# A change to a kernel

A Trainium2 kernel in Tile for eight cores. Each change is traced through the code before it is run; then its result is given, and at the end why.

## The inputs

From the reference program:

~~~python
kernel_name = 'mk_prb_d2_jaxref_r8_1bbb47'
~~~

The reference program's inputs, by name, type and shape, before any split over the cores:

~~~text
L0_attn_x: bfloat16 [2, 1024, 256]
L0_attn_Wq: bfloat16 [256, 256]
L0_attn_bq: bfloat16 [256]
L0_attn_Wk: bfloat16 [256, 64]
L0_attn_bk: bfloat16 [64]
L0_attn_Wv: bfloat16 [256, 64]
L0_attn_bv: bfloat16 [64]
L0_attn_Wo: bfloat16 [256, 256]
L0_attn_bo: bfloat16 [256]
L0_ffn_w_gating: bfloat16 [2, 256, 1024]
L0_ffn_w_linear: bfloat16 [1024, 256]
L1_attn_wq: bfloat16 [256, 256]
L1_attn_wk: bfloat16 [256, 256]
L1_attn_wv: bfloat16 [256, 256]
L1_attn_wo: bfloat16 [256, 256]
L1_attn_inv_freq: bfloat16 [8]
L1_ffn_w_gate_up: bfloat16 [2048, 256]
L1_ffn_w_proj: bfloat16 [256, 1024]
~~~

## The kernel

This version passes the check below. Parts that the changes do not touch are left out, as marked.

~~~python
import math
import ml_dtypes
import numpy as np
import concourse.bass as bass
from concourse import mybir
BF = mybir.dt.bfloat16
F32 = mybir.dt.float32
I32 = mybir.dt.int32
I16 = mybir.dt.int16
ALU = mybir.AluOpType
ACTF = mybir.ActivationFunctionType
AX = mybir.AxisListType
ALLC = ("core_a", "core_b", "hbm")
SHIFTROW = -56.0
BIG = 2.0 ** 100
NPAIR = 9
def input_shard_spec():
    return {
        "L0_attn_x": ("core_a", None, None),
        "L0_ffn_w_gating": (None, None, ALLC),
        "L0_ffn_w_linear": (ALLC, None),
        "L1_ffn_w_gate_up": (ALLC, None),
        "L1_ffn_w_proj": (None, ALLC),
        "L1_attn_wq": (ALLC, None),
        "L1_attn_wk": (ALLC, None),
        "L1_attn_wv": (ALLC, None),
        "L1_attn_wo": (ALLC, None),
    }
def _pair_block(j, i):
    return j - i if i <= j else i - j - 1
# ... lines 31 to 46 left out
def kernel(tc, ins, outs):
# ... lines 48 to 55 left out
    slot = np.arange(128) % 8
    onehot = (slot[None, :] == np.arange(8)[:, None]).astype(np.float32)
    msk = np.zeros((128, 706), np.float32)
    for j in range(4):
        msk[32 * j:32 * j + 8, 0:128] = onehot
        msk[32 * j:32 * j + 8, 128:640] = np.tile(-BIG * (1.0 - onehot), (1, 4))
# ... lines 62 to 66 left out
    wo_scr = nc.dram_tensor("wo_scr", [256, 256], BF)
    qkv_scr = [nc.dram_tensor("qkv_scr%d" % w, [256, 256], BF) for w in range(3)]
# ... lines 69 to 72 left out
    def ind(pj, i):
        return (pj * (-1) + (i + 7)) >> 3
    def block(pj, i):
        if i == 0:
            return pj
        if i >= 4:
            return pj * (-1) + (i - 1)
        t = ind(pj, i)
        return (pj + (-i)) + t * (pj * (-2) + (2 * i - 1))
    from contextlib import ExitStack
    with ExitStack() as es:
        sb = es.enter_context(tc.tile_pool(name="sb", bufs=1))
        wk_pool = es.enter_context(tc.tile_pool(name="wk", bufs=2))
        pP = es.enter_context(tc.tile_pool(name="pP", bufs=14))
        ps = es.enter_context(tc.tile_pool(name="ps", bufs=1, space=bass.MemoryType.PSUM))
        ET = mybir.EngineType
        es.enter_context(tc.manual_schedule(engines={ET.PE, ET.Activation, ET.DVE, ET.Pool}))
        def st_tile(shape, dt=F32, name="st"):
            return ps.tile(shape, dt, tag="st", bufs=3, name=name)
        def mm_tile(shape, dt=F32, name="mm"):
            return ps.tile(shape, dt, tag="mm", bufs=1, name=name)
        V = nc.vector
        S = nc.scalar
        G = nc.gpsimd
        PE = nc.tensor
        xs = sb.tile([128, NPAIR, 256], BF, name="xs")
        xin = ins["L0_attn_x"]
        def load_x(eng, pj, i):
            b = block(pj, i)
            if not isinstance(b, int):
                b = b.with_bounds(min_val=0, max_val=7)
            eng.dma_start(out=xs[:, i, :], in_=xin[0, bass.ds(b * 128, 128), :])
        tab = sb.tile([128, NPAIR, 18], F32, name="tab")
        cstt = sb.tile([128, 256], BF, name="cstt")
        wkv = sb.tile([128, 2, 128], BF, name="wkv")
        wq = sb.tile([128, 2, 256], BF, name="wq")
        brow = sb.tile([128, 640], BF, name="brow")
        wo = sb.tile([128, 2, 256], BF, name="wo")
        raw0 = sb.tile([128, 768], BF, name="raw0")
        raw1 = sb.tile([128, 768], BF, name="raw1")
        raw2 = sb.tile([128, 256], BF, name="raw2")
        epst = sb.tile([128, 1], F32, name="epst")
        V.memset(epst[:], 1e-5)
        dum = sb.tile([128, 4], F32, name="dum")
        S.activation(dum[:, 0:1], epst[:], ACTF.Sqrt)
        mhalf = sb.tile([128, 4], F32, name="mhalf")
        kpad = sb.tile([128, NPAIR, 8, 32], BF, name="kpad")
        S.memzero(brow[:])
        S.memzero(kpad[:, 1:8].rearrange("p a b d -> p (a b d)"))
        WQE = nc.gpsimd
# ... lines 123 to 125 left out
        WQE.dma_start(out=wq[:], in_=ins["L0_attn_Wq"].rearrange("(c p) n -> p c n", p=128))
        bias = lambda nm, o, n: nc.sync.dma_start(out=brow[0:1, o:o + n], in_=ins[nm][:].unsqueeze(0))
        load_x(nc.sync, pid_s, 0)
        load_x(nc.scalar, pid_a, 8)
# ... lines 130 to 141 left out
        G.dma_start(out=raw0[:, 512:768], in_=ins["L0_ffn_w_linear"][:, :])
# ... lines 143 to 148 left out
        nc.sync.dma_start(out=wo[:], in_=ins["L0_attn_Wo"].rearrange("(c p) n -> p c n", p=128))
        nc.sync.dma_start(out=brow[0:1, 384:640], in_=ins["L0_attn_bo"][:].unsqueeze(0))
        mskt = sb.tile([128, 706], BF, name="mskt")
        nc.sync.dma_start(out=mskt[:], in_=msk_d[:, :])
        ident = cstt[:, 0:128]
        tri = cstt[:, 128:256]
        ones = sb.tile([128, 128], BF, name="ones")
        V.memset(ones[:], 0.0)
        V.memset(ones[0:1, :], 1.0)
        zrow = sb.tile([1, 128], BF, name="zrow")
        V.memset(zrow[:], 0.0)
        onec = sb.tile([128, 1], BF, name="onec")
        V.memset(onec[:], 1.0)
        qpad = sb.tile([128, 2, 8, 4, 32], BF, name="qpad")
# ... lines 163 to 168 left out
        mv = sb.tile([128, NPAIR, 2], F32, name="mv")
        rstd = sb.tile([128, NPAIR], F32, name="rstd")
        nmr = sb.tile([128, NPAIR], F32, name="nmr")
        xn = sb.tile([128, NPAIR, 256], BF, name="xn")
        xnT = sb.tile([128, NPAIR, 2, 128], BF, name="xnT")
        qT = sb.tile([128, 2, 2, 4, 128], BF, name="qT")
        kT = sb.tile([128, NPAIR, 2, 128], BF, name="kT")
        vab = sb.tile([128, NPAIR, 8, 18], BF, name="vab")
        qsel = sb.tile([128, 3, 2, 4, 128], BF, name="qsel")
        mA = tab[:, :, 16:17]
        mB = tab[:, :, 17:18]
        def stats(t):
            st6 = wk_pool.tile([128, 6], F32, tag="st6", bufs=4, name="st6")
            V.bn_stats(st6[:], xs[:, t, :])
            V.bn_aggr(mv[:, t, :], st6[:])
        def pool_rsqrt(dst, var, n, add):
            a = wk_pool.tile([128, n], F32, tag="nwa", name="nwa")
            G.tensor_scalar(out=a[:], in0=var, scalar1=1.0, scalar2=add, op0=ALU.mult, op1=ALU.add)
            G.tensor_tensor(out=dst, in0=a[:], in1=mhalf[:, 0:n], op=ALU.pow)
        def xnorm(eng, t, dst=None):
            eng.tensor_scalar(out=xn[:, t, :] if dst is None else dst, in0=xs[:, t, :], scalar1=mv[:, t, 0:1], scalar2=rstd[:, t:t + 1], op0=ALU.subtract, op1=ALU.mult)
        def swap_rope(src, tabs, dst, shape, tagp):
            t1 = wk_pool.tile([128] + shape, F32, tag=tagp + "1", name="t1")
            t2 = wk_pool.tile([128] + shape, F32, tag=tagp + "2", name="t2")
            V.tensor_tensor(out=t1[:], in0=src, in1=tabs(0, 8, 1), op=ALU.mult)
            ix = (slice(None),) * len(shape)
            for e in range(2):
                V.tensor_tensor(out=t2[ix + (slice(e, None, 2),)], in0=src[ix + (slice(1 - e, None, 2),)], in1=tabs(8 + e, 16, 2), op=ALU.mult)
            V.tensor_tensor(out=dst, in0=t1[:], in1=t2[:], op=ALU.add)
        def kv_mm(pk, a, t):
            for kc in range(2):
                PE.matmul(pk[:, a, 0:128], lhsT=xnT[:, t, kc, :], rhs=wkv[:, kc, :], start=(kc == 0), stop=False)
            PE.matmul(pk[:, a, 0:128], lhsT=ones[:], rhs=brow[:, 0:128], start=False, stop=True)
        def sl(t0, T, step):
            return slice(t0, t0 + (T - 1) * step + 1, step)
        def k_side(pk, t0, T, step):
            ts = sl(t0, T, step)
            kv = pk[:, 0:T, 0:64].rearrange("p t (h d) -> p t h d", d=8)
            swap_rope(kv, lambda a, b, st: tab[:, ts, a:b:st].unsqueeze(2).to_broadcast([128, T, 8, (b - a + st - 1) // st]), kpad[:, ts, :, 0:8], [T, 8, 8], "rk%d" % T)
        def v_side(pk, t0, T, step, halves):
            ts = sl(t0, T, step)
            vv = pk[:, 0:T, 64:128].rearrange("p t (h d) -> p t h d", d=8)
            if "A" in halves:
                V.tensor_tensor(out=vab[:, ts, :, 0:8], in0=vv, in1=mA[:, ts].unsqueeze(2).to_broadcast([128, T, 8, 8]), op=ALU.mult)
            if "B" in halves:
                V.tensor_tensor(out=vab[:, ts, :, 9:17], in0=vv, in1=mB[:, ts].unsqueeze(2).to_broadcast([128, T, 8, 8]), op=ALU.mult)
        def k_tr(ptk, a, t):
            for s in range(2):
                PE.transpose(ptk[:, a, s, :], kpad[:, t, 4 * s:4 * s + 4, :].rearrange("p j d -> p (j d)"), ident)
        pay0 = sb.tile([128, 768], BF, name="pay0")
        pay1 = sb.tile([128, 1024], BF, name="pay1")
        gat0 = sb.tile([128, 8, 768], BF, name="gat0")
        gat1 = sb.tile([128, 8, 1024], BF, name="gat1")
        def weights0_a():
            e = sb.tile([128, 768], BF, name="w8e")
            V.tensor_scalar(out=e[:].bitcast(I16), in0=raw0[:].bitcast(I16), scalar1=0x7F80, scalar2=None, op0=ALU.bitwise_and)
            V.tensor_scalar(out=e[:], in0=e[:], scalar1=float(2.0 ** -6), scalar2=1.5 * 2.0 ** 4, op0=ALU.max, op1=ALU.mult)
            w0[0] = e
        def weights0_b():
            e = w0[0]
            t = sb.tile([128, 768], BF, name="w8t")
            G.tensor_tensor(out=t[:], in0=raw0[:], in1=e[:], op=ALU.add)
            rs67()
            G.tensor_tensor(out=pay0[:], in0=t[:], in1=e[:], op=ALU.subtract)
            G.tensor_scalar(out=pay0[:, 512:768], in0=pay0[:, 512:768], scalar1=0.5, scalar2=1.0, op0=ALU.mult, op1=ALU.mult)
        own = (0, 8)
        for t in own:
            stats(t)
            S.activation(rstd[:, t:t + 1], mv[:, t, 1:2], ACTF.Sqrt, bias=epst[:])
        pt2 = mm_tile([128, 2, 2, 128], BF, name="pt2")
        for a, t in enumerate(own):
            V.reciprocal(rstd[:, t:t + 1], rstd[:, t:t + 1])
# ... lines 241 to 243 left out
        V.tensor_copy(out=xnT[:, 0], in_=pt2[:, 0])
        S.copy(out=xnT[:, 8], in_=pt2[:, 1])
        S.activation(dum[:, 1:2], epst[:], ACTF.Exp)
        stats(4)
        stats(5)
        pool_rsqrt(rstd[:, 4:6], mv[:, 4:6, 1], 2, 1e-5)
        xnorm(G, 4)
        xnorm(G, 5)
        G.tensor_copy(out=vab[:, :, :, 8], in_=mA.to_broadcast([128, NPAIR, 8]))
        G.tensor_copy(out=vab[:, :, :, 17], in_=mB.to_broadcast([128, NPAIR, 8]))
        ffi = []
        xf = wk_pool.tile([128, 2, 256], F32, tag="xf", bufs=1, name="xf")
# ... lines 256 to 258 left out
        bqp = brow[:, 128:384].rearrange("p (s j g d) -> p s g j d", s=2, j=4, g=4)
        pa = [st_tile([128, 2, 512], F32, name="pa%d" % c) for c in range(2)]
        def q_mm(c):
            for s in range(2):
                o = pa[c][:, 1, 128 * s:128 * s + 128].rearrange("p (g j d) -> p g j d", g=4, j=4)
                for kc in range(2):
                    PE.matmul(o, lhsT=xnT[:, own[c], kc, :], rhs=wqp[:, kc, s], start=(kc == 0), stop=False)
                PE.matmul(o, lhsT=ones[:], rhs=bqp[:, s], start=False, stop=True)
        def kv_own(c):
            for kc in range(2):
                PE.matmul(pa[c][:, 0, 0:128], lhsT=xnT[:, own[c], kc, :], rhs=wkv[:, kc, :], start=(kc == 0), stop=False)
            PE.matmul(pa[c][:, 0, 0:128], lhsT=ones[:], rhs=brow[:, 0:128], start=False, stop=True)
        def q_rope(c, s0, n):
            swap_rope(pa[c][:, 1, 128 * s0:128 * s0 + 128 * n].rearrange("p (x d) -> p x d", d=8), lambda a, b, st: tab[:, own[c], a:b:st].unsqueeze(1).to_broadcast([128, 16 * n, (b - a + st - 1) // st]),
                      qpad[:, c, 4 * s0:4 * s0 + 4 * n, :, 0:8].rearrange("p x j d -> p (x j) d"), [16 * n, 8], "rq%d" % n)
        def k_own(c):
            kv = pa[c][:, 0, 0:64].rearrange("p (h d) -> p h d", d=8)
            swap_rope(kv, lambda x, y, st: tab[:, own[c], x:y:st].unsqueeze(1).to_broadcast([128, 8, (y - x + st - 1) // st]), kpad[:, own[c], :, 0:8], [8, 8], "rko")
        def v_own(c):
            V.tensor_tensor(out=vab[:, own[c], :, 9 * c:9 * c + 8], in0=pa[c][:, 0, 64:128].rearrange("p (h d) -> p h d", d=8), in1=(mB if c else mA)[:, own[c]].unsqueeze(1).to_broadcast([128, 8, 8]), op=ALU.mult)
        def q_tr(ptq, c, s0, n):
            for x in range(4 * s0, 4 * s0 + 4 * n):
                PE.transpose(ptq[:, x, :], qpad[:, c, x].rearrange("p j d -> p (j d)"), ident)
# ... lines 282 to 287 left out
        ptk0 = ps.tile([128, 2, 128], BF, tag="acc", name="ptk0")
        k_tr(ptk0[:].unsqueeze(1), 0, 0)
        q_rope(0, 0, 1)
        ptq0 = mm_tile([128, 8, 128], BF, name="ptq0")
        q_tr(ptq0, 0, 0, 1)
        S.copy(out=kT[:, 0], in_=ptk0[:])
# ... lines 294 to 296 left out
        def own8a():
            q_tr(ptq0, 0, 1, 1)
            k_own(1)
            ptk8 = ps.tile([128, 2, 128], BF, tag="acc", name="ptk8")
            k_tr(ptk8[:].unsqueeze(1), 0, 8)
            q_rope(1, 0, 2)
            v_own(1)
            V.tensor_copy(out=qT[:, 0, 1], in_=ptq0[:, 4:8])
            V.tensor_copy(out=kT[:, 8], in_=ptk8[:])
            weights0_a()
            stats(6)
            stats(7)
        def own8b():
            ptq1 = mm_tile([128, 8, 128], BF, name="ptq1")
            q_tr(ptq1, 1, 0, 2)
            V.tensor_copy(out=qT[:, 1].rearrange("p s g n -> p (s g) n"), in_=ptq1[:])
        def rs67():
            pool_rsqrt(rstd[:, 6:8], mv[:, 6:8, 1], 2, 1e-5)
        def xn67():
            for t in (6, 7):
                xnorm(V, t)
        def q_select():
            for i in (1, 2, 3):
                ci = ind(pid_v, i).with_bounds(min_val=0, max_val=1)
                V.tensor_copy(out=qsel[:, i - 1].rearrange("p s g n -> p (s g n)"), in_=qT[:, bass.ds(ci, 1)].rearrange("p c s g n -> p (c s g n)"))
        oN = sb.tile([128, 2, 256], BF, name="oN")
        oT = sb.tile([128, 2, 256], BF, name="oT")
        last_pair = 3
        accs = {}
        def s_exp(m, s, i):
            sps = [st_tile([128, 2, 512], name="sp") for _ in range(2)]
            for j in range(4):
                if i == 0:
# ... lines 330 to 336 left out
            for jj in range(2):
                P = pP.tile([128, 2, 4, 128], BF, tag="P", name="P")
                S.activation(P[:].rearrange("p a g n -> p (a g n)"), sps[jj][:].rearrange("p a n -> p (a n)"), ACTF.Exp, scale=1.0 / math.sqrt(8.0))
                Ps.append(P)
            return Ps
        def mask(P, eng):
            eng.tensor_tensor(out=P[:].rearrange("p a g n -> p (a g) n"), in0=P[:].rearrange("p a g n -> p (a g) n"), in1=tri.unsqueeze(1).to_broadcast([128, 8, 128]), op=ALU.mult)
        def acc_init(s):
            accs[s] = ps.tile([128, 16, 18], F32, tag="acc", name="acc%d" % s)
            PE.matmul(accs[s][:].rearrange("p a b -> p (a b)"), lhsT=zrow[:], rhs=brow[0:1, 0:288], start=True, stop=False, skip_group_check=True)
        def pv(s, i, jj, P):
            lo, hi = (0, 9) if i == 0 else ((9, 18) if i >= 4 else (0, 18))
            for a in range(2):
                j = jj * 2 + a
                for g in range(4):
                    PE.matmul(accs[s][:, j * 4 + g, lo:hi], lhsT=P[:, a, g, :], rhs=vab[:, i, s * 4 + j, lo:hi], start=False, stop=(i == last_pair), skip_group_check=True)
        yo = [sb.tile([128, 256 + 4 * c], BF, name="yo%d" % c) for c in range(2)]
        def in_range(rec, n, k):
            t = wk_pool.tile([128, 32], F32, tag="okt", name="okt")
            V.tensor_scalar(out=t[:, 0:n], in0=rec, scalar1=1e-30, scalar2=None, op0=ALU.is_ge)
            V.scalar_tensor_tensor(out=t[:, 0:n], in0=rec, scalar=1e30, in1=t[:, 0:n], op0=ALU.is_le, op1=ALU.mult)
            V.tensor_reduce(out=yo[1][:, 256 + k:257 + k], in_=t[:, 0:n], axis=AX.X, op=ALU.min)
        recs = {}
        def attn_out(s):
            av = accs[s][:].rearrange("p h (c e) -> p h c e", c=2)
            rec = wk_pool.tile([128, 16, 2], F32, tag="rec", name="rec")
            recs[s] = rec
            V.reciprocal(rec[:], av[:, :, :, 8])
            for c in range(2):
                V.tensor_tensor(out=oN[:, c, 128 * s:128 * s + 128].rearrange("p (h d) -> p h d", d=8), in0=av[:, :, c, 0:8], in1=rec[:, :, c:c + 1].to_broadcast([128, 16, 8]), op=ALU.mult)
        def attn_tr(s, tile_fn):
            pto = tile_fn([128, 2, 128], BF, name="pto")
            for c in range(2):
                PE.transpose(pto[:, c, :], oN[:, c, 128 * s:128 * s + 128], ident)
            V.tensor_copy(out=oT[:, s, :], in_=pto[:].rearrange("p c n -> p (c n)"))
        ob = {}
        def o_tile(t0, shape, dt, name):
            if t0 == 4:
                return ps.tile(shape, dt, tag="acc", name=name)
            return mm_tile(shape, dt, name=name)
        def others_tr(t0, T):
            p = o_tile(t0, [128, T, 2, 128], BF, "pt2b")
            for a in range(T):
                for c in range(2):
                    PE.transpose(p[:, a, c, :], xn[:, t0 + a, c * 128:(c + 1) * 128], ident)
            ob[t0] = p
        def others_ev(t0, T):
            V.tensor_copy(out=xnT[:, t0:t0 + T], in_=ob[t0][:])
        def others_mm(t0, T):
            pk = o_tile(t0, [128, T, 128], F32, "pk")
            ob[t0] = pk
            for a in range(T):
                kv_mm(pk, a, t0 + a)
        def others_rope(t0, T):
            k_side(ob[t0], t0, T, 1)
            v_side(ob[t0], t0, T, 1, "AB" if t0 < 4 else "B")
        def others_kt(t0, T):
            ptk = o_tile(t0, [128, T, 2, 128], BF, "ptk")
            for a in range(T):
                k_tr(ptk, a, t0 + a)
            ob[t0] = ptk
        def others_ke(t0, T):
            V.tensor_copy(out=kT[:, t0:t0 + T], in_=ob[t0][:])
        def rs123():
            pool_rsqrt(rstd[:, 1:4], mv[:, 1:4, 1], 3, 1e-5)
        def others_xn():
            for t in (1, 2, 3):
                xnorm(V, t)
        hold = []
        def weights1():
            w3 = raw1[:].rearrange("p (g n) -> p g n", n=64)
            sc = sb.tile([128, 12], F32, name="sc")
            V.tensor_reduce(out=sc[:], in_=w3, axis=AX.X, op=ALU.add, apply_absolute_value=True)
            scb = sb.tile([128, 12], BF, name="scb")
            V.tensor_scalar(out=scb[:], in0=sc[:], scalar1=1.0 / 64.0, scalar2=1e-8, op0=ALU.mult, op1=ALU.max)
            hold.append(scb)
            rsc = sb.tile([128, 12], F32, name="rsc")
            V.reciprocal(rsc[:], scb[:])
            hold.append(rsc)
        def weights1_w():
            w3 = raw1[:].rearrange("p (g n) -> p g n", n=64)
            rsc = hold.pop()
            wn = sb.tile([128, 12, 64], F32, name="wn")
            G.tensor_tensor(out=wn[:], in0=w3, in1=rsc[:].unsqueeze(2).to_broadcast([128, 12, 64]), op=ALU.mult)
            hold.append(wn)
        def weights1_b():
            wn, scb = hold[1], hold[0]
            wa = sb.tile([128, 12, 64], BF, name="wa")
            wb = sb.tile([128, 12, 64], BF, name="wb")
            V.tensor_scalar(out=wa[:], in0=wn[:], scalar1=0.501953125, scalar2=None, op0=ALU.is_gt)
            V.tensor_scalar(out=wb[:], in0=wn[:], scalar1=-0.501953125, scalar2=None, op0=ALU.is_lt)
            G.tensor_tensor(out=wa[:], in0=wa[:], in1=wb[:], op=ALU.subtract)
            what = sb.tile([128, 12, 64], BF, name="what")
            G.tensor_tensor(out=what[:], in0=wa[:], in1=scb[:].unsqueeze(2).to_broadcast([128, 12, 64]), op=ALU.mult)
            hold.append(what)
        def weights1_t():
            whf = hold[2][:].rearrange("p g n -> p (g n)")
            pt = mm_tile([128, 8, 128], BF, name="pt")
            for hb in range(2):
                for kc in range(2):
                    PE.transpose(pt[:, hb * 2 + kc, :], whf[:, hb * 256 + kc * 128:hb * 256 + kc * 128 + 128], ident)
            for dc in range(2):
                PE.transpose(pt[:, 4 + dc, :], whf[:, 512 + dc * 128:512 + dc * 128 + 128], ident)
            for kc in range(2):
                PE.transpose(pt[:, 6 + kc, :], raw2[:, kc * 128:kc * 128 + 128], ident)
            V.tensor_copy(out=pay1[:], in_=pt[:].rearrange("p a b -> p (a b)"))
        def gather0():
            with tc.collective(replica_groups=[list(range(8))], shared_outs=[gat0[:]], sems=1) as cc:
                (ra,) = cc.sems
                ia = cc.remote_dma_broadcast_einops(gat0[:], pay0[:], remote_sem=ra, repeat="R p f -> S p R f")
                cc.wait_inc(ra, ia, acquire=[gat0[:]])
        def gather1():
            with tc.collective(replica_groups=[list(range(8))], shared_outs=[gat1[:]], sems=1) as cc:
                (rb,) = cc.sems
                ib = cc.remote_dma_broadcast_einops(gat1[:], pay1[:], remote_sem=rb, repeat="R p f -> S p R f")
                cc.wait_inc(rb, ib, acquire=[gat1[:]])
        wg = gat0[:, :, 0:512].rearrange("p r (g c n) -> p r g c n", g=2, c=2)
        wlin = gat0[:, :, 512:768]
        wgu = gat1[:, :, 0:512].rearrange("p r (h c n) -> p r h c n", h=2, c=2)
        wpr = gat1[:, :, 512:768]
        wat = gat1[:, :, 768:1024].rearrange("p r (c w n) -> p r c w n", c=2, w=4)
        wat2 = sb.tile([128, 2, 4, 256], BF, name="wat2")
        woT = sb.tile([128, 8, 256], BF, name="woT")
        def l1_weights():
            for kc in range(2):
                G.tensor_copy(out=wat2[:, kc].rearrange("p w (r n) -> p w r n", r=8), in_=wat[:, :, kc].rearrange("p r w n -> p w r n"))
            nc.sync.dma_start(out=wo_scr[:, :].rearrange("(c p) n -> p c n", p=128), in_=wat2[:, :, 3, :])
            for j in range(4):
                nc.sync.dma_start(out=woT[32 * j:32 * j + 32], in_=wo_scr[:, :].rearrange("(h p) o -> p h o", p=32))
        xq = sb.tile([128, 2, 256], BF, name="xq")
        xqT = sb.tile([128, 2, 256], BF, name="xqT")
        actq = sb.tile([128, 8, 256], BF, name="actq")
        def ffn0_in_e():
            e = wk_pool.tile([128, 2, 256], F32, tag="xe", bufs=1, name="xe")
            V.tensor_scalar(out=e[:].bitcast(I32), in0=xf[:].bitcast(I32), scalar1=0x7F800000, scalar2=None, op0=ALU.bitwise_and)
            V.tensor_scalar(out=e[:], in0=e[:], scalar1=2.0 ** -6, scalar2=1.5 * 2.0 ** 20, op0=ALU.max, op1=ALU.mult)
            ffi.append(e)
        def ffn0_in_g():
            e = ffi[0]
            G.tensor_tensor(out=xf[:], in0=xf[:], in1=e[:], op=ALU.add)
            G.tensor_tensor(out=xq[:], in0=xf[:], in1=e[:], op=ALU.subtract)
        def ffn0_in_t():
            ptx = mm_tile([128, 2, 2, 128], BF, name="ptx")
            for c in range(2):
                for kc in range(2):
                    PE.transpose(ptx[:, kc, c, :], xq[:, c, kc * 128:(kc + 1) * 128], ident)
            V.tensor_copy(out=xqT[:], in_=ptx[:].rearrange("p k c n -> p k (c n)"))
        gu0 = {}
        def ffn0_mm(h2, gu):
            pg = mm_tile([128, 2, 256], F32, name="pg")
            for a in range(2):
                hb = h2 * 2 + a
                for kc in range(2):
                    PE.matmul(pg[:, a, :], lhsT=wg[:, hb, gu, kc, :], rhs=xqT[:, kc, :], start=(kc == 0), stop=(kc == 1))
            dst = wk_pool.tile([128, 2, 256], BF, tag="gu%d" % gu, name="gu")
            gu0[(h2, gu)] = dst
            V.tensor_copy(out=dst[:], in_=pg[:])
        def ffn0_tanh(h2):
            gb = gu0[(h2, 0)]
            w1 = wk_pool.tile([128, 2, 256], BF, tag="w1", name="w1")
            G.tensor_tensor(out=w1[:], in0=gb[:], in1=gb[:], op=ALU.mult)
            G.tensor_scalar(out=w1[:], in0=w1[:], scalar1=0.044715, scalar2=1.0, op0=ALU.mult, op1=ALU.add)
            G.tensor_tensor(out=w1[:], in0=w1[:], in1=gb[:], op=ALU.mult)
            gu0[(h2, 3)] = w1
        def ffn0_tanh2(h2):
            th = wk_pool.tile([128, 2, 256], F32, tag="th", name="th")
            S.activation(th[:], gu0[(h2, 3)][:], ACTF.Tanh, scale=math.sqrt(2.0 / math.pi))
            gu0[(h2, 2)] = th
        def ffn0_act(h2):
            gb, ub, th = (gu0[(h2, x)] for x in range(3))
            g2 = wk_pool.tile([128, 2, 256], BF, tag="g2", name="g2")
            V.scalar_tensor_tensor(out=g2[:], in0=th[:], scalar=1.0, in1=gb[:], op0=ALU.add, op1=ALU.mult)
            V.tensor_tensor(out=g2[:], in0=g2[:], in1=ub[:], op=ALU.mult)
            e = wk_pool.tile([128, 512], BF, tag="a8e", name="e")
            gf = g2[:].rearrange("p a n -> p (a n)")
            V.tensor_scalar(out=e[:].bitcast(I16), in0=gf.bitcast(I16), scalar1=0x7F80, scalar2=None, op0=ALU.bitwise_and)
            V.tensor_scalar(out=e[:], in0=e[:], scalar1=2.0 ** -5, scalar2=1.5 * 2.0 ** 4, op0=ALU.max, op1=ALU.mult)
            gu0[(h2, 4)] = (gf, e)
        def ffn0_act_b(h2):
            gf, e = gu0[(h2, 4)]
            t = wk_pool.tile([128, 512], BF, tag="a8t", name="t")
            V.tensor_tensor(out=t[:], in0=gf, in1=e[:], op=ALU.add)
            V.tensor_tensor(out=actq[:, 2 * h2:2 * h2 + 2, :].rearrange("p a n -> p (a n)"), in0=t[:], in1=e[:], op=ALU.subtract)
        xw = {}
        def px_w(h2):
            if h2 == 0:
                xw[0] = mm_tile([128, 2, 256], F32, name="px")
            px = xw[0]
            for c in range(2):
                for hb in (2 * h2, 2 * h2 + 1):
                    PE.matmul(px[:, c, :], lhsT=actq[:, hb, c * 128:(c + 1) * 128], rhs=wlin[:, hb, :], start=(hb == 0 and c == 0), stop=False, skip_group_check=True)
        def px_o(s):
            px = xw[0]
            for c in range(2):
                PE.matmul(px[:, c, :], lhsT=oT[:, s, c * 128:(c + 1) * 128], rhs=wo[:, s, :], start=False, stop=(s == 1), skip_group_check=True)
                if s == 0:
                    PE.matmul(px[:, c, :], lhsT=ones[:], rhs=brow[:, 384:640], start=False, stop=False, skip_group_check=True)
                    PE.matmul(px[:, c, :], lhsT=ident, rhs=xs[:, 8 * c, :], start=False, stop=False, skip_group_check=True)
        dg = {}
        dgpv = lambda m, jj: pv(seq[m][0], seq[m][1], jj, dg[m][jj])
        hooks = {
            0: [own8a, weights0_b],
            1: [own8b, lambda: others_tr(4, 2), gather0, lambda: others_ev(4, 2), xn67],
            2: [lambda: others_mm(4, 2), lambda: others_rope(4, 2), lambda: others_tr(6, 2), lambda: others_ev(6, 2), ffn0_in_e],
            3: [lambda: others_kt(4, 2), lambda: others_mm(6, 2), lambda: others_ke(4, 2), lambda: mask(dg[0][0], G), lambda: others_rope(6, 2), lambda: mask(dg[0][1], V)],
            4: [lambda: acc_init(0), lambda: others_kt(6, 2), lambda: others_ke(6, 2), lambda: stats(1), lambda: stats(2), lambda: stats(3), rs123],
            5: [lambda: dgpv(0, 0), lambda: dgpv(0, 1), ffn0_in_g, others_xn, lambda: mask(dg[2][1], V), lambda: mask(dg[2][0], G)],
            6: [lambda: others_tr(1, 3), lambda: others_ev(1, 3), q_select],
            7: [lambda: dgpv(2, 1), lambda: others_mm(1, 3), lambda: others_rope(1, 3), lambda: mask(dg[1][0], G)],
            8: [lambda: dgpv(2, 0), lambda: others_kt(1, 3), lambda: others_ke(1, 3), ffn0_in_t],
            9: [lambda: ffn0_mm(0, 0), lambda: ffn0_tanh(0), weights1],
            10: [lambda: ffn0_mm(0, 1), lambda: mask(dg[1][1], V), weights1_w],
            11: [lambda: ffn0_mm(1, 0), lambda: ffn0_tanh2(0), lambda: mask(dg[3][0], V), lambda: ffn0_tanh(1)],
            12: [lambda: ffn0_mm(1, 1), lambda: ffn0_act(0), weights1_b],
            13: [lambda: attn_out(0), lambda: ffn0_mm(2, 0), lambda: ffn0_act_b(0), lambda: ffn0_tanh2(1), lambda: ffn0_tanh(2)],
            14: [lambda: acc_init(1), lambda: dgpv(1, 0), lambda: ffn0_mm(2, 1), lambda: ffn0_act(1), lambda: mask(dg[3][1], V)],
            15: [lambda: dgpv(1, 1), lambda: ffn0_mm(3, 0), lambda: ffn0_act_b(1), lambda: ffn0_tanh2(2), lambda: ffn0_tanh(3), lambda: in_range(recs[0][:].rearrange("p h c -> p (h c)"), 32, 0)],
            16: [lambda: dgpv(3, 0), lambda: ffn0_mm(3, 1), lambda: ffn0_act(2), weights1_t, gather1],
            17: [lambda: dgpv(3, 1), lambda: attn_tr(0, mm_tile), lambda: ffn0_tanh2(3), lambda: ffn0_act_b(2), lambda: px_w(0), lambda: ffn0_act(3), l1_weights, lambda: px_w(1), lambda: ffn0_act_b(3)],
        }
        pre = {}
        seq = [(0, 0), (1, 0), (0, 8), (1, 8), (0, 4), (0, 5), (0, 6), (0, 7), (1, 4), (1, 5), (0, 1), (0, 2), (0, 3), (1, 6), (1, 7), (1, 1), (1, 2), (1, 3)]
        pend = []
        for m, (s, i) in enumerate(seq):
            for fn in pre.get(m, ()):
                fn()
            Ps = s_exp(m, s, i)
            if m < 4:
                dg[m] = Ps
            else:
                pend += [(s, i, jj, Ps[jj]) for jj in range(2)]
            n = 0
            while n < 4:
                due = [p for p in pend if p[0] in accs and p[3] not in Ps]
                if not due:
                    break
                p = due[0]
                pend.remove(p)
                pv(*p)
                n += 1
            for fn in hooks.get(m, ()):
                fn()
        S.activation(dum[:, 2:3], epst[:], ACTF.Sqrt)
        for p in pend:
            pv(*p)
        attn_out(1)
        px_w(2)
        px_o(0)
        px_w(3)
        attn_tr(1, st_tile)
        px_o(1)
        cache = {}
        def T(shape, dt, name):
            if name not in cache:
                cache[name] = sb.tile(shape, dt, name=name)
            return cache[name]
        def post(slow):
            px = xw[0]
            x1 = T([128, 2, 256], F32, "x1")
            mv1 = T([128, 2, 2], F32, "mv1")
            sts = [wk_pool.tile([128, 6], F32, tag="st6", bufs=4, name="st6b") for _ in range(2)]
            for c in range(2):
                V.bn_stats(sts[c][:], px[:, c, :])
            for c in range(2):
                V.bn_aggr(mv1[:, c, :], sts[c][:])
            rs1 = T([128, 2], F32, "rs1")
            S.activation(rs1[:], mv1[:, :, 1], ACTF.Sqrt, bias=epst[:])
            S.copy(out=x1[:], in_=px[:])
            S.activation(dum[:, 3:4], epst[:], ACTF.Exp)
            V.reciprocal(rs1[:], rs1[:])
            xb = T([128, 2, 256], BF, "xb")
            pt3 = ps.tile([128, 2, 2, 128], BF, tag="acc", name="pt3")
            for c in range(2):
                V.tensor_scalar(out=xb[:, c, :], in0=px[:, c, :], scalar1=mv1[:, c, 0:1], scalar2=rs1[:, c:c + 1], op0=ALU.subtract, op1=ALU.mult)
                for kc in range(2):
                    PE.transpose(pt3[:, kc, c, :], xb[:, c, kc * 128:(kc + 1) * 128], ident)
            xbT = T([128, 2, 256], BF, "xbT")
            V.tensor_copy(out=xbT[:], in_=pt3[:].rearrange("p k c n -> p k (c n)"))
            q2 = T([128, 3, 16, 64], BF, "q2")
            qkvT = [T([128, 2, 256], BF, "qkvT%d" % w) for w in range(3)]
            xbp = xbT[:].rearrange("p k (c j i a) -> p k (j i) c a", c=2, j=4, i=8)
            def qkv1(w, weng):
                pw = st_tile([128, 2, 256], F32, name="pwv")
                for b in range(2):
                    for kc in range(2):
                        PE.matmul(pw[:, b, :].rearrange("p (x c a) -> p x c a", c=2, a=4), lhsT=wat2[:, kc, w, 128 * b:128 * b + 128], rhs=xbp[:, kc], start=(kc == 0), stop=(kc == 1))
                if w == 1:
                    S.copy(out=qkvT[w][:], in_=pw[:])
                else:
                    V.tensor_copy(out=qkvT[w][:], in_=pw[:])
                weng.dma_start(out=qkv_scr[w].rearrange("(b p) t -> p b t", p=128), in_=qkvT[w][:])
            def q2_read(eng, w, j):
                eng.dma_start(out=q2[32 * j:32 * j + 16, w], in_=qkv_scr[w][:, 64 * j:64 * j + 64].rearrange("(h d) t -> d h t", d=16))
            vg = T([128, 32, 17], BF, "vg")
            V.memset(vg[:, :, 16:17], 1.0)
            if not slow:
                in_range(recs[1][:].rearrange("p h c -> p (h c)"), 32, 1)
            par = T([128, 2], F32, "par")
            V.tensor_copy(out=par[:], in_=mskt[:, 704:706])
            hT = T([128, 8, 256], BF, "hT")
            h2T = T([128, 8, 256], BF, "h2T")
            def ffn1(b):
                pg = mm_tile([128, 2, 256], F32, name="pg1") if b % 2 else ps.tile([128, 2, 256], F32, tag="acc", name="pg1")
                for gu in range(2):
                    for kc in range(2):
                        PE.matmul(pg[:, gu, :], lhsT=wgu[:, gu * 4 + b // 2, b % 2, kc, :], rhs=xbT[:, kc, :], start=(kc == 0), stop=(kc == 1))
                th = wk_pool.tile([128, 256], F32, tag="th", name="th1")
                S.activation(th[:], pg[:, 0], ACTF.Tanh, scale=0.5)
                gg = wk_pool.tile([128, 256], F32, tag="xf", bufs=1, name="gg1")
                V.scalar_tensor_tensor(out=gg[:], in0=th[:], scalar=1.0, in1=pg[:, 0], op0=ALU.add, op1=ALU.mult)
                V.tensor_tensor(out=hT[:, b, :], in0=gg[:], in1=pg[:, 1], op=ALU.mult)
                G.tensor_tensor(out=h2T[:, b, :], in0=hT[:, b, :], in1=hT[:, b, :], op=ALU.mult)
            def lane(w, j, a, rows):
                return q2[32 * j:32 * j + rows, w].rearrange("p h t -> p (h t)")[:, a::8]
            P1 = {}
            def s1(c):
                tiles = [st_tile([128, 2, 4, 128], name="sp1") for _ in range(2)]
                for j in range(4):
                    PE.matmul(tiles[j // 2][:, j % 2].rearrange("p a n -> p (a n)"), lhsT=mskt[32 * j:32 * j + 8, 0:128], rhs=mskt[32 * j:32 * j + 8, 128:640], start=True, stop=False, skip_group_check=True)
                for a4 in range(4):
                    for j in range(4):
                        PE.matmul(tiles[j // 2][:, j % 2, a4, :], lhsT=lane(1, j, c * 4 + a4, 16), rhs=lane(0, j, c * 4 + a4, 16), start=False, stop=True, skip_group_check=True)
                P1[c] = []
                for jp in range(2):
                    P = pP.tile([128, 8, 128], BF, tag="P", name="P1")
                    S.activation(P[:], tiles[jp][:].rearrange("p a b n -> p (a b) n"), ACTF.Exp, scale=0.25)
                    P1[c].append(P)
            def s1_slow(c):
                tiles = [st_tile([128, 2, 4, 128], name="sp1") for _ in range(2)]
                for j in range(4):
                    PE.matmul(tiles[j // 2][:, j % 2].rearrange("p a n -> p (a n)"), lhsT=mskt[32 * j:32 * j + 8, 0:128], rhs=mskt[32 * j:32 * j + 8, 128:640], start=True, stop=False, skip_group_check=True)
# ... lines 668 to 671 left out
                for jp in range(2):
                    Pq = pP.tile([128, 8, 128], BF, tag="P", name="Pq")
                    for jj in range(2):
                        mx = wk_pool.tile([128, 4], F32, tag="mx1", name="mx1")
                        V.tensor_reduce(out=mx[:], in_=tiles[jp][:, jj], axis=AX.X, op=ALU.max)
                        sm = wk_pool.tile([128, 4, 128], F32, tag="th", name="sm1")
                        V.tensor_tensor(out=sm[:], in0=tiles[jp][:, jj], in1=mx[:].unsqueeze(2).to_broadcast([128, 4, 128]), op=ALU.subtract)
                        S.activation(Pq[:, 4 * jj:4 * jj + 4], sm[:], ACTF.Exp, scale=0.25)
                    pq = mm_tile([128, 8, 128], BF, name="pq")
                    for x in range(8):
                        PE.transpose(pq[:, x, :], Pq[:, x, :], ident)
                    P = pP.tile([128, 8, 128], BF, tag="P", name="P1")
                    V.tensor_copy(out=P[:], in_=pq[:])
                    P1[c].append(P)
            def v_tr():
                pvst = st_tile([128, 2, 512], F32, name="pv01")
                pvs = [pvst[:, 0, 0:128], pvst[:, 1, 0:128], mm_tile([128, 128], F32, name="pv2")[:], ps.tile([128, 128], F32, tag="acc", name="pv3")[:]]
                for g in range(32):
                    j, a = g % 4, g // 4
                    PE.matmul(pvs[j][:, 16 * a:16 * a + 16], lhsT=lane(2, j, a, 16), rhs=ident[32 * j:32 * j + 16, 32 * j:32 * j + 16], start=True, stop=True)
                for j in range(4):
                    V.tensor_copy(out=vg[:, 8 * j:8 * j + 8, 0:16], in_=pvs[j].rearrange("p (a d) -> p a d", d=16))
# ... lines 694 to 700 left out
            def pv1(c):
                po = st_tile([128, 16, 17], F32, name="po")
                for x in range(16):
                    PE.matmul(po[:, x, :], lhsT=P1[c][x // 8][:, x % 8, :], rhs=vg[:, (x // 4) * 8 + c * 4 + x % 4, :], start=True, stop=True)
                r2 = wk_pool.tile([128, 16, 1], F32, tag="r2", name="r2")
                V.reciprocal(r2[:], po[:, :, 16:17])
                if not slow:
                    rng.append((c, r2))
                ob = wk_pool.tile([128, 16, 32], BF, tag="ob", name="ob")
                for e in range(2):
                    V.scalar_tensor_tensor(out=ob[:, :, 16 * e:16 * e + 16], in0=po[:, :, 0:16], scalar=par[:, e:e + 1], in1=r2[:].to_broadcast([128, 16, 16]), op0=ALU.mult, op1=ALU.mult)
                obs[c] = ob
            def tr1(c):
                po2 = st_tile([128, 4, 64], F32, name="po2")
                for x in range(16):
                    j, a = x // 4, x % 4
                    PE.matmul(po2[32 * j:32 * j + 32, a, :], lhsT=obs[c][:, x, :], rhs=mskt[:, 640:704], start=True, stop=True)
                S.copy(out=o2T[c][:].rearrange("p h i a -> p a h i"), in_=po2[:].rearrange("p a (h i) -> p a h i", i=8))
            def ffn1_out(c):
                pf = mm_tile([128, 256], F32, name="pf")
                for b in range(8):
                    PE.matmul(pf[:], lhsT=hT[:, b, c * 128:(c + 1) * 128], rhs=wpr[:, b, :], start=(b == 0), stop=(b == 7))
                V.scalar_tensor_tensor(out=xf1[:, c, :], in0=pf[:], scalar=rr[:, c:c + 1], in1=x1[:, c, :], op0=ALU.mult, op1=ALU.add)
            def ffn1_norm():
                prr = ps.tile([128, 2], F32, tag="acc", name="prr")
                for c in range(2):
                    for b in range(8):
                        PE.matmul(prr[:, c:c + 1], lhsT=h2T[:, b, c * 128:(c + 1) * 128], rhs=onec[:], start=(b == 0), stop=(b == 7))
                V.tensor_scalar(out=rv[:], in0=prr[:], scalar1=1.0 / 1024.0, scalar2=4.0 * eps, op0=ALU.mult, op1=ALU.add)
                G.tensor_tensor(out=rr[:], in0=rv[:], in1=mhalf[:, 0:2], op=ALU.pow)
            def wo1(c):
                pws = st_tile([128, 256], F32, name="pw2")
                for h in range(8):
                    for j in range(4):
                        PE.matmul(pws[32 * j:32 * j + 32, :], lhsT=o2T[c][32 * j:32 * j + 32, h].rearrange("p i a -> p (i a)"), rhs=woT[32 * j:32 * j + 32, h, :], start=(h == 0), stop=(h == 7), skip_group_check=True)
                V.tensor_tensor(out=yo[c][:, 0:256], in0=pws[:], in1=xf1[:, c, :], op=ALU.add)
            def out1(c):
                n = 256 + 4 * c
                ev = T([128, 8, n], BF, "every%d" % c)
                with tc.collective(replica_groups=[list(range(8))], shared_outs=[ev[:]], sems=1) as cc:
                    inc = cc.remote_dma_broadcast_einops(ev[:], yo[c][:], remote_sem=cc.sems[0], repeat="R p f -> S p R f")
                    cc.wait_inc(cc.sems[0], inc, acquire=[ev[:]])
                for b in range(2):
                    e4 = ev[:, 4 * b:4 * b + 4, 0:256]
                    (nc.sync, nc.scalar if c else nc.sync)[b].dma_start(out=out[b, 512 * c:512 * c + 512, :].rearrange("(j p) n -> p j n", p=128), in_=e4[:, ::-1, :] if c else e4)
# ... lines 746 to 768 left out
            for c, r2 in rng:
                in_range(r2[:].rearrange("p h c -> p (h c)"), 16, 2 + c)
            ffn1_out(1)
            wo1(1)
# ... lines 773 to 775 left out
        pfl = ps.tile([1, 8, 4], F32, tag="acc", name="pfl")
        PE.matmul(pfl[:], lhsT=onec[:], rhs=flags, start=True, stop=True)
        tot = sb.tile([1, 1], F32, name="tot")
        V.tensor_reduce(out=tot[:], in_=pfl[:].rearrange("p a b -> p (a b)"), axis=AX.X, op=ALU.add)
        bad = sb.tile([1, 1], I32, name="bad")
        V.tensor_scalar(out=bad[:], in0=tot[:], scalar1=8.0 * 128.0 * 4.0 - 0.5, scalar2=None, op0=ALU.is_lt)
        bad_r = nc.values_load(bad[0:1, 0:1], min_val=0, max_val=1)
        def attn0_slow():
            wf = hold[1][:].rearrange("p g n -> p (g n)")
            rm = [wf[:, 0:128].rearrange("p (x j i) -> p x j i", x=8, j=4), wf[:, 128:384].rearrange("p (x j i) -> p x j i", x=8, j=4)]
            mx = wf[:, 384:416]
            pen = [wf[:, 448:452], wf[:, 452:460]]
            neg = wf[:, 512:640]
            ptm = mm_tile([128, 128], BF, name="ptm")
            PE.transpose(ptm[:], tri, ident)
            V.tensor_scalar(out=neg, in0=ptm[:], scalar1=1.0, scalar2=BIG, op0=ALU.subtract, op1=ALU.mult)
            V.tensor_scalar(out=pen[0], in0=tab[:, 0:4, 16], scalar1=1.0, scalar2=BIG, op0=ALU.subtract, op1=ALU.mult)
            V.tensor_scalar(out=pen[1], in0=tab[:, 1:9, 17], scalar1=1.0, scalar2=BIG, op0=ALU.subtract, op1=ALU.mult)
            for c in range(2):
                for i0 in ((0,), (1, 5))[c]:
                    for x in range(8):
                        sps = [st_tile([128, 2, 512], name="spm") for _ in range(2)]
                        for j in range(4):
                            PE.matmul(sps[j // 2][:, j % 2, :], lhsT=qT[32 * j:32 * j + 8, c, x // 4, x % 4, :], rhs=kT[32 * j:32 * j + 8, i0:i0 + 4, x // 4, :], start=True, stop=True)
                        for jj in range(2):
                            if i0 != 1:
                                o = 0 if c == 0 else 384
                                V.tensor_tensor(out=sps[jj][:, :, o:o + 128], in0=sps[jj][:, :, o:o + 128], in1=neg.unsqueeze(1).to_broadcast([128, 2, 128]), op=ALU.add)
                            V.tensor_reduce(out=rm[c][:, x, 2 * jj:2 * jj + 2, (0 if i0 != 5 else 4):(4 if i0 != 5 else 8)], in_=sps[jj][:].rearrange("p a (i k) -> p a i k", k=128), axis=AX.X, op=ALU.max)
                r = rm[c].rearrange("p x j i -> p (x j) i")
                V.tensor_tensor(out=r, in0=r, in1=pen[c].unsqueeze(1).to_broadcast([128, 32, 4 + 4 * c]), op=ALU.add)
                V.tensor_reduce(out=mx, in_=r, axis=AX.X, op=ALU.max)
                V.tensor_scalar(out=qpad[:, c, :, :, 8], in0=mx.rearrange("p (x j) -> p x j", j=4), scalar1=-1.0, scalar2=None, op0=ALU.mult)
                ptq = mm_tile([128, 8, 128], BF, name="ptqs")
                q_tr(ptq, c, 0, 2)
                V.tensor_copy(out=qT[:, c].rearrange("p s g n -> p (s g) n"), in_=ptq[:])
            q_select()
            for s in range(2):
                acc_init(s)
                for i in (0, 8, 4, 5, 6, 7, 1, 2, 3):
                    for jj, P in enumerate(s_exp(0, s, i)):
                        V.tensor_scalar(out=P[:], in0=P[:], scalar1=1e30, scalar2=None, op0=ALU.min)
                        if i in (0, 8):
                            mask(P, V)
                        pv(s, i, jj, P)
                attn_out(s)
                attn_tr(s, st_tile)
            for h2 in range(4):
                px_w(h2)
            for s in range(2):
                px_o(s)
# ... lines 827 to 830 left out
~~~

## The check

Each version is built for the chip and then run in the instruction-level simulator with its race detector on. The run must end, and the outputs must be finite and agree with the reference within bounds. A version can fail by a data race, a semaphore race, a deadlock, NaN or inf, wrong values, a read of memory that it has not written, or a refusal by the build. The simulator fills memory that was never written with NaN and refuses most reads of bytes that still belong to an earlier tile. Tile gives a tile its slot at its first write; tiles of one tag take their slots in the order in which the code first writes them, while other ready work may be reordered; a deadlock over slots is found when the kernel is built.

## Change 1, to the kernel above

~~~diff
--- before.py
+++ after.py
@@ -420,17 +420,19 @@
             G.tensor_tensor(out=wn[:], in0=w3, in1=rsc[:].unsqueeze(2).to_broadcast([128, 12, 64]), op=ALU.mult)
             hold.append(wn)
         def weights1_b():
-            wn, scb = hold[1], hold[0]
+            wn = hold[1]
             wa = sb.tile([128, 12, 64], BF, name="wa")
             wb = sb.tile([128, 12, 64], BF, name="wb")
             V.tensor_scalar(out=wa[:], in0=wn[:], scalar1=0.501953125, scalar2=None, op0=ALU.is_gt)
             V.tensor_scalar(out=wb[:], in0=wn[:], scalar1=-0.501953125, scalar2=None, op0=ALU.is_lt)
             G.tensor_tensor(out=wa[:], in0=wa[:], in1=wb[:], op=ALU.subtract)
+            hold.append(wa)
+        def weights1_c():
             what = sb.tile([128, 12, 64], BF, name="what")
-            G.tensor_tensor(out=what[:], in0=wa[:], in1=scb[:].unsqueeze(2).to_broadcast([128, 12, 64]), op=ALU.mult)
+            G.tensor_tensor(out=what[:], in0=hold[2][:], in1=hold[0][:].unsqueeze(2).to_broadcast([128, 12, 64]), op=ALU.mult)
             hold.append(what)
         def weights1_t():
-            whf = hold[2][:].rearrange("p g n -> p (g n)")
+            whf = hold[3][:].rearrange("p g n -> p (g n)")
             pt = mm_tile([128, 8, 128], BF, name="pt")
             for hb in range(2):
                 for kc in range(2):
@@ -488,7 +490,7 @@
                 hb = h2 * 2 + a
                 for kc in range(2):
                     PE.matmul(pg[:, a, :], lhsT=wg[:, hb, gu, kc, :], rhs=xqT[:, kc, :], start=(kc == 0), stop=(kc == 1))
-            dst = wk_pool.tile([128, 2, 256], BF, tag="gu%d" % gu, name="gu")
+            dst = wk_pool.tile([128, 2, 256], BF, tag="gu%d" % gu, bufs=3 - gu, name="gu")
             gu0[(h2, gu)] = dst
             V.tensor_copy(out=dst[:], in_=pg[:])
         def ffn0_tanh(h2):
@@ -520,7 +522,7 @@
         xw = {}
         def px_w(h2):
             if h2 == 0:
-                xw[0] = mm_tile([128, 2, 256], F32, name="px")
+                xw[0] = st_tile([128, 2, 256], F32, name="px")
             px = xw[0]
             for c in range(2):
                 for hb in (2 * h2, 2 * h2 + 1):
@@ -537,22 +539,22 @@
         hooks = {
             0: [own8a, weights0_b],
             1: [own8b, lambda: others_tr(4, 2), gather0, lambda: others_ev(4, 2), xn67],
-            2: [lambda: others_mm(4, 2), lambda: others_rope(4, 2), lambda: others_tr(6, 2), lambda: others_ev(6, 2), ffn0_in_e],
-            3: [lambda: others_kt(4, 2), lambda: others_mm(6, 2), lambda: others_ke(4, 2), lambda: mask(dg[0][0], G), lambda: others_rope(6, 2), lambda: mask(dg[0][1], V)],
-            4: [lambda: acc_init(0), lambda: others_kt(6, 2), lambda: others_ke(6, 2), lambda: stats(1), lambda: stats(2), lambda: stats(3), rs123],
-            5: [lambda: dgpv(0, 0), lambda: dgpv(0, 1), ffn0_in_g, others_xn, lambda: mask(dg[2][1], V), lambda: mask(dg[2][0], G)],
-            6: [lambda: others_tr(1, 3), lambda: others_ev(1, 3), q_select],
-            7: [lambda: dgpv(2, 1), lambda: others_mm(1, 3), lambda: others_rope(1, 3), lambda: mask(dg[1][0], G)],
-            8: [lambda: dgpv(2, 0), lambda: others_kt(1, 3), lambda: others_ke(1, 3), ffn0_in_t],
-            9: [lambda: ffn0_mm(0, 0), lambda: ffn0_tanh(0), weights1],
-            10: [lambda: ffn0_mm(0, 1), lambda: mask(dg[1][1], V), weights1_w],
-            11: [lambda: ffn0_mm(1, 0), lambda: ffn0_tanh2(0), lambda: mask(dg[3][0], V), lambda: ffn0_tanh(1)],
-            12: [lambda: ffn0_mm(1, 1), lambda: ffn0_act(0), weights1_b],
-            13: [lambda: attn_out(0), lambda: ffn0_mm(2, 0), lambda: ffn0_act_b(0), lambda: ffn0_tanh2(1), lambda: ffn0_tanh(2)],
-            14: [lambda: acc_init(1), lambda: dgpv(1, 0), lambda: ffn0_mm(2, 1), lambda: ffn0_act(1), lambda: mask(dg[3][1], V)],
-            15: [lambda: dgpv(1, 1), lambda: ffn0_mm(3, 0), lambda: ffn0_act_b(1), lambda: ffn0_tanh2(2), lambda: ffn0_tanh(3), lambda: in_range(recs[0][:].rearrange("p h c -> p (h c)"), 32, 0)],
-            16: [lambda: dgpv(3, 0), lambda: ffn0_mm(3, 1), lambda: ffn0_act(2), weights1_t, gather1],
-            17: [lambda: dgpv(3, 1), lambda: attn_tr(0, mm_tile), lambda: ffn0_tanh2(3), lambda: ffn0_act_b(2), lambda: px_w(0), lambda: ffn0_act(3), l1_weights, lambda: px_w(1), lambda: ffn0_act_b(3)],
+            2: [lambda: others_mm(4, 2), lambda: others_rope(4, 2), lambda: others_tr(6, 2), lambda: others_ev(6, 2), ffn0_in_e, ffn0_in_g],
+            3: [lambda: others_kt(4, 2), lambda: others_mm(6, 2), lambda: others_ke(4, 2), lambda: others_rope(6, 2)],
+            4: [lambda: acc_init(0), lambda: others_kt(6, 2), lambda: stats(1), lambda: others_ke(6, 2), lambda: stats(2), lambda: stats(3), rs123],
+            5: [ffn0_in_t, lambda: mask(dg[0][0], V), lambda: mask(dg[0][1], V), others_xn, lambda: mask(dg[2][0], G)],
+            6: [lambda: dgpv(0, 0), lambda: dgpv(0, 1), lambda: others_tr(1, 3), lambda: others_ev(1, 3), q_select, lambda: mask(dg[1][0], G)],
+            7: [lambda: others_mm(1, 3), lambda: others_rope(1, 3), lambda: mask(dg[2][1], V), lambda: mask(dg[1][1], G)],
+            8: [lambda: dgpv(2, 0), lambda: others_kt(1, 3), lambda: others_ke(1, 3), lambda: dgpv(2, 1), weights1, weights1_w],
+            9: [lambda: ffn0_mm(0, 0), lambda: ffn0_tanh(0)],
+            10: [lambda: ffn0_mm(0, 1), weights1_b],
+            11: [lambda: ffn0_mm(1, 0), lambda: ffn0_tanh2(0), lambda: ffn0_tanh(1)],
+            12: [lambda: ffn0_mm(1, 1), lambda: mask(dg[3][0], V), weights1_c],
+            13: [lambda: attn_out(0), lambda: ffn0_mm(2, 0), lambda: ffn0_act(0), lambda: ffn0_tanh2(1), lambda: ffn0_tanh(2)],
+            14: [lambda: acc_init(1), lambda: dgpv(1, 0), lambda: ffn0_mm(3, 0), lambda: ffn0_act_b(0), lambda: ffn0_tanh(3), lambda: mask(dg[3][1], V)],
+            15: [lambda: dgpv(1, 1), lambda: ffn0_mm(2, 1), lambda: ffn0_act(1), lambda: ffn0_tanh2(2), lambda: in_range(recs[0][:].rearrange("p h c -> p (h c)"), 32, 0)],
+            16: [lambda: dgpv(3, 0), lambda: ffn0_mm(3, 1), lambda: ffn0_act_b(1), lambda: ffn0_act(2), lambda: ffn0_tanh2(3)],
+            17: [weights1_t, gather1, lambda: dgpv(3, 1), lambda: px_w(0), lambda: px_w(1), lambda: attn_tr(0, mm_tile), lambda: ffn0_act_b(2), lambda: ffn0_act(3), lambda: ffn0_act_b(3), l1_weights],
         }
         pre = {}
         seq = [(0, 0), (1, 0), (0, 8), (1, 8), (0, 4), (0, 5), (0, 6), (0, 7), (1, 4), (1, 5), (0, 1), (0, 2), (0, 3), (1, 6), (1, 7), (1, 1), (1, 2), (1, 3)]
~~~

### Trace

1. The hunks in order.
 - `weights1_b`/`weights1_c`/`weights1_t`: the list `hold` gains an entry (`wa`), the second G multiply moves to `weights1_c`, and `weights1_t` indexes `hold[3]`.
 - `ffn0_mm`: tag `gu0` gets 3 slots and `gu1` gets 2. Each slot is 2·256·2 = 1024 bytes.
 - `px_w`: `px` moves from PSUM tag `mm` (1 slot) to `st` (3 slots).
 - `hooks`: masks, `dgpv`, the `ffn0_*` stages, `weights1*` and `gather1` are reordered. This touches tags `P` (14), `mm`, `acc`, `gu*`, `w1`, `th`, `g2`, `a8e`, `a8t`.

2. `hold` by hand. `weights1` gives [scb, rsc]. `weights1_w` pops rsc and appends wn, giving [scb, wn]. `weights1_b` reads `hold[1]` = wn and gives [scb, wn, wa]. `weights1_c` reads `hold[2]` = wa and `hold[0]` = scb, then appends what at index 3. `weights1_t` reads `hold[3]` = what. `attn0_slow` uses `hold[1]`, which is still the F32 wn. The hooks run these at 8, 8, 10, 12 and 17, each after its producer. The G multiply has SBUF operands of the same dtypes as before, so the indices and operands are consistent.

3. Does each `dg` tile get one mask before its product? dg[0][0] and dg[0][1]: V at 5, products at 6. dg[2][0]: G at 5, product at 8. dg[2][1]: V at 7, product at 8. dg[1][0]: G at 6, product at 14. dg[1][1]: G at 7, product at 15. dg[3][0]: V at 12, product at 16. dg[3][1]: V at 14, product at 17. That is eight masks and eight products, each once. `P` is an SBUF tile, so G may touch it.

4. Can the 14 slots of `P` deadlock now that `dgpv` runs later? PE, Activation, DVE and Pool keep code order under `manual_schedule`, so it is enough that a tile's slot is freed by code written earlier. Count of live tiles after the exps of group m, then after the drain and hooks:
 - m=3: 8. m=4: 10, no drain, because `acc_init(0)` comes in hook 4.
 - m=5: 12, drain of (0,4), 10. m=6: 12, drain 10, dg[0] leaves 8.
 - m=7: 10, drain 8. m=8: 10, drain 8, dg[2] leaves 6.
 - m=9: 8. m=10: 10. m=11: 12, drain 10. m=12: 12, drain 10.
 - m=13: 12, drain of (0,3), 10. m=14: 12, nothing due for s=1; hook 14 runs `dgpv(1, 0)`, 11.
 - m=15: 13, drain of four, 9, then 8. m=16: 10, 6, 5. m=17: 7, 3, 2.
 The peak is 13 of 14, so every exp finds a slot freed by earlier code.

5. Are the accumulations complete before they are read? For s=0, dg[0] runs at 6, dg[2] at 8, and (0,3) with `stop` drains at m=13, before `attn_out(0)` in hook 13. `acc_init(1)` in hook 14 reuses the single `acc` slot after that reader. For s=1, dg[3][1] runs in hook 17 and (1,3) in the loop after it, before `attn_out(1)`. `others_ke(4, 2)` in hook 3 reads the last `acc` tile before `acc_init(0)`.

6. Tag `mm`, one slot. `others_tr(6,2)` at 2 is read by `others_ev` at 2. `others_mm(6,2)` at 3 is read by rope at 3. `others_kt(6,2)` at 4 is read by ke at 4; `stats(1)` between them is only V work. `ffn0_in_t` at 5 copies at once. `others_tr(1,3)`, `others_mm(1,3)` and `others_kt(1,3)` run at 6, 7 and 8, each read in its own hook. The eight `ffn0_mm` at 9 to 16 copy at once. At 17, `weights1_t` copies to `pay1`, then `attn_tr(0, mm_tile)` copies to `oT`. Every successor is written after its predecessor's reader, so no wait points forward.

7. Input stages. `ffn0_in_e` is followed by `ffn0_in_g` in hook 2; G writes `xq`, PE transposes it in hook 5, and `xqT` exists before hook 9. `rs123` at 4 follows `stats(1)` to `stats(3)`, and `others_xn` at 5 precedes `others_tr(1, 3)` at 6. `others_ke(4, 2)` at 3 precedes m=4, `others_ke(6, 2)` at 4 precedes m=6, and `others_ke(1, 3)` at 8 and `q_select` at 6 precede m=10. Every moved read has its writer ahead of it.

8. The `gu` tags. The gu=0 order is now h2 = 0, 1, 2, 3 at 9, 11, 13, 14. With three slots, h2=3 takes the slot of h2=0, last read by `ffn0_act(0)` in hook 13, before 14. With two slots, h2=2 at 13 would have waited on `ffn0_act(0)`, written after it in the same hook on the same engine V; the third slot removes that. gu=1 is written at 10, 12, 15, 16: (2,1) reuses (0,1), read at 13; (3,1) reuses (1,1), read by `ffn0_act(1)` in hook 15. No cycle remains there.

9. The two-slot tags. `w1`: tiles at 9, 11, 13, 14; tile 2 follows `ffn0_tanh2(0)` at 11, and tile 3 follows `ffn0_tanh2(1)` at 13. `th`: at 11, 13, 15, 16; tile 2 follows `ffn0_act(0)` at 13, tile 3 follows `ffn0_act(1)` at 15. `g2` and `a8e`: at 13, 15, 16, 17; tile 2 at 16 follows `ffn0_act_b(0)` at 14, tile 3 at 17 follows `ffn0_act_b(1)` at 16. `gu0` keys exist in time: act(2) at 16 has mm(2,1) and tanh2(2) from 15, and act(3) has mm(3,1) and tanh2(3) from 16.

10. `px` in `st`. A slot holds [128,2,512] F32, 4096 bytes, two banks; three slots take 6 banks, and `mm` and `acc` one each, which fills 8. `px` is 2·256·4 = 2048 bytes, one bank from the slot's start. Do old written-bits leak in from the scores? The first matmul, hb=0 and c=0, has `start=True`; the Trainium skill's PSUM page states that this clears the bits of the whole 2 KiB bank over the quadrants written, here all four. So c=1 overwrites first and then adds.

11. Does `px` starve `st`? It comes after the last `s_exp` of the main loop. `attn_tr(1, st_tile)` takes one more, leaving three slots for px, pto and one other. `post` reads `px` with `bn_stats`, `S.copy` and the `xb` scaling before `qkv1` can run, since that needs `xbT`. In `attn0_slow` the score pairs and `pto` tiles precede `px_w`, which draws a fresh `st` tile. Parts of `s_exp` are left out; the printed slot uses fit.

12. Are `px_w` inputs ready? hb 0–1 come from `ffn0_act_b(0)` at 14, hb 2–3 from `ffn0_act_b(1)` at 16, and hb 4–7 in hook 17 before `px_w(2)` and `px_w(3)`. `oT[:, 0]` is written in hook 17 before `px_o(0)`.

13. Collectives. `gather0` still precedes `gather1`, `pay1` is written by `weights1_t` just before `gather1`, and `l1_weights` reads `gat1` after it with G. Each gather keeps its own semaphore. After `gather1` G has only `l1_weights` in the hooks, so a Pool wait there holds nothing that the send needs. SBUF grows by 1024 bytes; the whole total cannot be formed.

14. Forecast: a pass. The riskiest new access is the write of the fourth `gu0` tile in hook 14, closed by `bufs=3 - gu` and `ffn0_act(0)` in hook 13. Next come the 13 live `P` tiles at m=15, under 14, and `px` in an `st` bank, closed by its first `start=True`. The remaining doubt is the space total and the unseen lines.

Verdict before the run: it passes the check (chance of passing: 91 in 100).

### Result

The version passed the check.

## Why change 1 passed

A near version deadlocked:

~~~text
concourse.bass_interp.DeadlockException: Deadlock detected!
Tile gu_810 (needed by I-811, InstTensorCopy from kernel.py::495) is waiting for a slot of tag 'gu0' of pool 'wk' (bufs=2); all of that tag's slots are held by gu_672, gu_731.
Tile pg_844 (needed by I-845, InstMatmult from kernel.py::492) is waiting for a slot of tag 'mm' of pool 'ps' (bufs=1); all of that tag's slots are held by pg_805.
If the tiles on a line above must be live at the same time, raise bufs= for their tag or give some of them another tag.
Core 0, ins I-813, InstTensorScalarPtr from kernel.py::510 deadlocked waiting for instruction I-811, InstTensorCopy from kernel.py::495 to start in instruction I-813
[cut]
~~~

From that version to this one:

~~~diff
--- before.py
+++ after.py
@@ -491,5 +491,5 @@
                 for kc in range(2):
                     PE.matmul(pg[:, a, :], lhsT=wg[:, hb, gu, kc, :], rhs=xqT[:, kc, :], start=(kc == 0), stop=(kc == 1))
-            dst = wk_pool.tile([128, 2, 256], BF, tag="gu%d" % gu, name="gu")
+            dst = wk_pool.tile([128, 2, 256], BF, tag="gu%d" % gu, bufs=3 - gu, name="gu")
             gu0[(h2, gu)] = dst
             V.tensor_copy(out=dst[:], in_=pg[:])
~~~

The rule is the stated slot rule: a third tile of a two-slot tag cannot be written until one of the two before it is released. Engine order comes from the code (`tc.manual_schedule`).

The easiest place to break was tag `gu0`. Change 1 moves `ffn0_act(0)` from hook 12 to hook 13, behind `ffn0_mm(2, 0)`. Tiles of `ffn0_mm(0, 0)` and `ffn0_mm(1, 0)` are then both live when the third is written. `ffn0_act(0)` is the last reader of the first tile, and its V instructions follow the V copy that writes the third. `bufs=3 - gu` gives gu=0 three slots, so that copy needs no release. The fourth tile, in hook 14, comes after `ffn0_act(0)`.

The near version differs only in this argument, so it keeps the pool's `bufs=2`. Its message names the pair: gu_810, written by I-811, finds both slots held by gu_672 and gu_731, and I-813, an InstTensorScalarPtr, waits for I-811 to start. I-813 is from line 510. Counted on from line 495, the V copy in the hunk above, line 510 is the `V.scalar_tensor_tensor` of `ffn0_act`, and the first such call written after the third tile's copy is `ffn0_act(0)`. The wait of pg_844 on pg_805 follows: by the numbering, pg_805 is the `mm` tile of the same `ffn0_mm` call (its four matmuls lie between 805 and 810), so I-811 is the copy that reads it, and it cannot be released while I-811 waits.

The kernel before the change ran with two slots because `ffn0_act(0)` stood in hook 12, before the third tile in hook 13, and `ffn0_act(1)` in hook 14, before the fourth in hook 15. `gu1` keeps two.

The trace in hindsight. The forecast was right. One premise is loose: if step 13 means by a Pool wait at `gather1` one made by `cc.wait_inc`, `cc.wait_inc` as called here only declares the coming count and holds no engine; this core's later accesses to `gat1` wait for that count, first the G copies of `l1_weights`. Its conclusion stands. Step 8 decided it: with two slots, h2=2 at 13 "would have waited on `ffn0_act(0)`", which is the near version's deadlock. Step 14 names the fourth tile as riskiest; the near run stopped at the third, which step 8 covers.

Recounted: P peaks at 13 of 14 at m=15, the products number eight, the `st` tag takes six banks, and `gu0` grows by 1024 bytes. The pass settles, for the checker only, the open SBUF total and the unseen parts of `s_exp` that step 11 set aside. Nothing here shows a run on a chip (not run).

To carry over. When stages are reordered under a manual schedule, count, for each tag, the tiles live at each write, and check that the last reader of the tile to be evicted does not come later on the same engine as the new tile's writer.
